# A change to a kernel

A Trainium2 kernel in Tile for eight cores. Each change is traced through the code before it is run; then its result is given, and at the end why.

## The inputs

From the reference program:

~~~python
kernel_name = 'mk_adaln_d1_jaxref_r4_593f93'
~~~

The reference program's inputs, by name, type and shape, before any split over the cores:

~~~text
L0_attn_hidden_states: bfloat16 [4, 512, 512]
L0_attn_q_w: bfloat16 [512, 512]
L0_attn_q_b: bfloat16 [512]
L0_attn_k_w: bfloat16 [512, 512]
L0_attn_k_b: bfloat16 [512]
L0_attn_v_w: bfloat16 [512, 512]
L0_attn_v_b: bfloat16 [512]
L0_attn_o_w: bfloat16 [512, 512]
L0_attn_o_b: bfloat16 [512]
L0_ffn_W1: bfloat16 [2048, 512]
L0_ffn_W2: bfloat16 [512, 2048]
L0_ffn_W3: bfloat16 [2048, 512]
L0_c: bfloat16 [4, 512]
L0_wmod: bfloat16 [512, 3072]
~~~

## The kernel

This version passes the check below.

~~~python
import ml_dtypes
import numpy as np
import concourse.bass as bass
import concourse.tile as tile
from concourse import mybir
BF = mybir.dt.bfloat16
F32 = mybir.dt.float32
ACTF = mybir.ActivationFunctionType
OP = mybir.AluOpType
P = 128
ALL = ("core_a", "core_b", "hbm")
def input_shard_spec():
    return {
        "L0_attn_hidden_states": (("core_a", "core_b"), "hbm", None),
        "L0_attn_q_w": (ALL, None),
        "L0_attn_k_w": (ALL, None),
        "L0_attn_v_w": (ALL, None),
        "L0_attn_o_w": (ALL, None),
        "L0_ffn_W1": (ALL, None),
        "L0_ffn_W2": (ALL, None),
        "L0_ffn_W3": (ALL, None),
        "L0_wmod": (None, ALL),
    }
def _hadamard(n):
    h = np.ones((1, 1))
    while h.shape[0] < n:
        h = np.block([[h, h], [h, -h]])
    return h
def _consts():
    c = np.zeros((P, 3 * P), np.float32)
    c[:, 0:P] = np.eye(P)
    c[:, P : 2 * P] = np.kron(np.eye(8), _hadamard(16))
    c[:, 2 * P : 3 * P] = _hadamard(P)
    return c.astype(ml_dtypes.bfloat16)
def kernel(tc: tile.TileContext, ins: dict, outs: list) -> None:
    nc = tc.nc
    ET = mybir.EngineType
    with tc.manual_schedule(engines={ET.PE, ET.Activation, ET.DVE, ET.Pool, ET.SP}):
        _body(tc, nc, ins, outs)
def _body(tc, nc, ins, outs):
    out = outs[0]
    x_in = ins["L0_attn_hidden_states"][:, :, :].flatten_outer_dims()
    cst_d = nc.inline_tensor(_consts(), name="cst")
    groups = [list(range(8))]
    V, S, PE = nc.vector, nc.scalar, nc.tensor
    def after(inst, dep):
        tc.add_manual_dep(
            inst.ins,
            dep.ins.name,
            mybir.DependencyInfo(mybir.DependencyClass.Sync, mybir.DependencyReason.DATA),
            reason="late load",
        )
    with tc.sbuf_pool(name="sb", bufs=1) as sb, tc.psum_pool(name="ps", bufs=1) as ps:
        def T(shape, dt, name):
            return sb.tile(shape, dt, name=name)
        def tp(shape):
            return ps.tile(shape, BF, name="tp", tag="tp", bufs=2)
        def mm(shape):
            return ps.tile(shape, F32, name="mm", tag="mm", bufs=6)
        identt = T([P, P], BF, "identt")
        cst = T([P, 2 * P], BF, "cst")
        wk = T([64, 512], BF, "wk")
        wv = T([64, 512], BF, "wv")
        wqo = T([P, 512], BF, "wqo")
        w1 = T([P, 2, 512], BF, "w1")
        w3 = T([P, 2, 512], BF, "w3")
        w2 = T([P, 8, P], BF, "w2")
        wm = T([P, 4, 384], BF, "wm")
        xt = T([P, 2, 512], BF, "xt")
        ct = T([4, 512], BF, "ct")
        qb4 = T([4, P], BF, "qb4")
        kb1 = T([1, 512], BF, "kb1")
        ob1 = T([1, 512], BF, "ob1")
        vbb = T([P, 512], BF, "vbb")
        nc.sync.dma_start(out=wk[:], in_=ins["L0_attn_k_w"][:, :])
        S.dma_start(out=ct[:], in_=ins["L0_c"][:, :])
        nc.sync.dma_start(out=wm[:], in_=ins["L0_wmod"][:, :].rearrange("(k p) c -> p k c", p=P))
        S.dma_start(out=identt[:], in_=cst_d[:, 0:P])
        nc.sync.dma_start(out=xt[:], in_=x_in.rearrange("(t p) d -> p t d", p=P))
        nc.sync.dma_start(out=wv[:], in_=ins["L0_attn_v_w"][:, :])
        nc.sync.dma_start(out=wqo[0:64, :], in_=ins["L0_attn_q_w"][:, :])
        nc.sync.dma_start(out=wqo[64:128, :], in_=ins["L0_attn_o_w"][:, :])
        nc.sync.dma_start(out=kb1[:], in_=ins["L0_attn_k_b"][:].rearrange("(k p) -> k p", k=1))
        nc.sync.dma_start(out=qb4[:], in_=ins["L0_attn_q_b"][:].rearrange("(k p) -> k p", p=P))
        nc.sync.dma_start(out=ob1[:], in_=ins["L0_attn_o_b"][:].rearrange("(k p) -> k p", k=1))
        ident = identt[:]
        bdh = cst[:, 0:P]
        h128 = cst[:, P : 2 * P]
        ones = T([1, P], BF, "ones")
        V.memset(ones[:], 1.0)
        tiny = T([1, 2], F32, "tiny")
        V.memset(tiny[:], 0.0)
        nhalf = T([P, 2], F32, "nhalf")
        V.memset(nhalf[:], -0.5)
        vaug = T([P, 2, 16, 33], BF, "vaug")
        V.memset(vaug[:, :, :, 32:33], 1.0)
        bd = T([P, 4, 4, 33], BF, "bd")
        V.memset(bd[:], 0.0)
        batch = V.snap(V.partition_id() // 2)
        wkT_l = T([P, 4, 64], BF, "wkT_l")
        wvT_l = T([P, 4, 64], BF, "wvT_l")
        wqoT_l = T([P, 2, 4, 64], BF, "wqoT_l")
        w13T_l = [[T([P, 4, P], BF, f"w13T_l{a}{w}") for w in range(2)] for a in range(2)]
        w2T_l = T([P, 16, 64], BF, "w2T_l")
        mod_l = T([P, 3, 4], F32, "mod_l")
        kv_l = T([P, 4, 33], BF, "kv_l")
        ych = [(0, 0, 512), (1, 0, 256), (1, 256, 512)]
        y_l = [T([P, hi - lo], BF, f"y_l{c}") for c, (t, lo, hi) in enumerate(ych)]
        wkT = T([P, 8, 4, 64], BF, "wkT")
        wvT = T([P, 8, 4, 64], BF, "wvT")
        wqT = T([P, 4, 8, 64], BF, "wqT")
        woT = T([P, 8, 4, 64], BF, "woT")
        w13T = [[T([P, 8, 4, P], BF, f"w13T{a}{w}") for w in range(2)] for a in range(2)]
        w2T = T([P, 8, 16, 64], BF, "w2T")
        mod_g = T([P, 8, 3, 4], F32, "mod_g")
        kv_g = T([P, 8, 4, 33], BF, "kv_g")
        y_g = [T([P, 8, hi - lo], BF, f"y_g{c}") for c, (t, lo, hi) in enumerate(ych)]
        with tc.collective(
            replica_groups=groups,
            shared_outs=[t[:] for t in (wkT, wvT, wqT, woT, *w13T[0], *w13T[1], w2T, mod_g, kv_g, *y_g)],
            sems=14,
        ) as cc:
            sems = iter(cc.sems)
            def gather(dst, src, pat):
                s = next(sems)
                inc = cc.remote_dma_broadcast_einops(dst[:], src, remote_sem=s, repeat=pat)
                cc.wait_inc(s, inc, acquire=[dst[:]])
            def copy(eng, dst, src):
                return (V.tensor_copy if eng == 0 else S.copy)(dst, src)
            def prep4(nat, rows, dst, eng):
                pt = tp([P, 4, rows])
                for i in range(4):
                    PE.transpose(pt[:, i, :], nat[:, i * P : (i + 1) * P], ident[0:rows, 0:rows])
                src = pt[:] if len(dst.shape) == 3 else pt[:].rearrange("p a (w c) -> p w a c", w=2)
                return copy(eng, dst, src)
            prep4(wk, 64, wkT_l[:], 0)
            gather(wkT, wkT_l[:], "R p a b -> S p R a b")
            sc = T([4, 512], BF, "sc")
            S.activation(sc[:], ct[:], ACTF.Silu)
            S.activation(tiny[:, 1:2], tiny[:, 0:1], ACTF.Exp)
            scT = T([P, 4, 4], BF, "scT")
            pt = tp([P, 4, 4])
            for k in range(4):
                PE.transpose(pt[:, k, :], sc[:, k * P : (k + 1) * P], ident[0:4, 0:4])
            early = copy(0, scT[:], pt[:])
            pm = mm([P, 3, 4])
            for j in range(3):
                for k in range(4):
                    PE.matmul(pm[:, j, :], wm[:, k, j * P : (j + 1) * P], scT[:, k, :], start=(k == 0), stop=(k == 3))
            copy(1, mod_l[:], pm[:])
            gather(mod_g, mod_l[:], "R p a b -> S p R a b")
            d = nc.sync.dma_start(out=w1[:], in_=ins["L0_ffn_W1"][:, :].rearrange("(a p) i -> p a i", p=P))
            after(d, early)
            prep4(wv, 64, wvT_l[:], 1)
            st1 = T([P, 2, 6], F32, "st1")
            mv1 = T([P, 2, 2], F32, "mv1")
            rs1 = T([P, 2], F32, "rs1")
            n1 = T([P, 2, 512], BF, "n1")
            def ln_stat(src, t, st, mv, rs):
                V.bn_stats(st[:, t, :], src)
                V.bn_aggr(mv[:, t, :], st[:, t, :])
                V.tensor_scalar(rs[:, t : t + 1], mv[:, t, 1:2], 1e-5, None, OP.add)
                nc.gpsimd.tensor_tensor(rs[:, t : t + 1], rs[:, t : t + 1], nhalf[:, t : t + 1], OP.pow)
            def ln_apply(src, dst, t, mv, rs):
                V.tensor_scalar(dst[:, t, :], src, mv[:, t, 0:1], rs[:, t : t + 1], OP.subtract, OP.mult)
            for t in range(2):
                ln_stat(xt[:, t, :], t, st1, mv1, rs1)
            gather(wvT, wvT_l[:], "R p a b -> S p R a b")
            for t in range(2):
                ln_apply(xt[:, t, :], n1, t, mv1, rs1)
            prep4(wqo, P, wqoT_l[:], 1)
            gather(wqT, wqoT_l[:, 0], "R p a c -> S p a R c")
            gather(woT, wqoT_l[:, 1], "R p a c -> S p R a c")
            mod = T([P, 24], F32, "mod")
            mg = mod_g[:].rearrange("p r j b -> p (r j) b")
            V.tensor_copy(mod[:], mg[:, :, bass.ds(batch, 1)].rearrange("p a b -> p (a b)"))
            modv = mod[:].rearrange("p (c i) -> p c i", c=6)
            sc1 = T([P, 2, 4], F32, "sc1")
            V.tensor_scalar(sc1[:], modv[:, 1:5:3, :], 1.0, None, OP.add)
            def make_hT(n_, t, dst, shift_c, which):
                pt = tp([P, 4, P])
                for i in range(4):
                    PE.transpose(pt[:, i, :], n_[:, t, i * P : (i + 1) * P], ident)
                last = None
                for i in range(4):
                    s, b = sc1[:, which, i : i + 1], modv[:, shift_c, i : i + 1]
                    o = dst[:, i, t * P : (t + 1) * P]
                    if i % 2 == 1:
                        last = S.activation(o, pt[:, i, :], ACTF.Identity, bias=b, scale=s)
                    else:
                        V.tensor_scalar(o, pt[:, i, :], s, b, OP.mult, OP.add)
                return last
            hT = T([P, 4, 256], BF, "hT")
            make_hT(n1, 0, hT, 0, 0)
            late = make_hT(n1, 1, hT, 0, 0)
            for dst, src in (
                (vbb[:], ins["L0_attn_v_b"][:].partition_broadcast(P)),
                (w3[:], ins["L0_ffn_W3"][:, :].rearrange("(a p) i -> p a i", p=P)),
                (cst[:], cst_d[:, P : 3 * P]),
                (w2[:], ins["L0_ffn_W2"][:, :].flatten().rearrange("(g p f) -> p g f", p=P, f=P)),
            ):
                after(nc.sync.dma_start(out=dst, in_=src), late)
            kp = T([P, 2, 512], BF, "kp")
            ke = T([P, 2, 512], BF, "ke")
            pks = []
            for t in range(2):
                pk = mm([P, 512])
                pks.append(pk)
                PE.matmul(pk[:], ones[:], kb1[:], start=True, stop=False)
                for i in range(4):
                    PE.matmul(pk[:], hT[:, i, t * P : (t + 1) * P], wkT[:, :, i, :], start=False, stop=(i == 3))
                S.activation(ke[:, t, :], pk[:], ACTF.Relu, scale=-1.0)
                S.activation(ke[:, t, :], ke[:, t, :], ACTF.Exp, scale=-1.0)
            for t in range(2):
                pv = mm([P, 512])
                for i in range(4):
                    PE.matmul(pv[:], hT[:, i, t * P : (t + 1) * P], wvT[:, :, i, :], start=(i == 0), stop=(i == 3))
                V.scalar_tensor_tensor(kp[:, t, :], pks[t][:], 1.0, ke[:, t, :], OP.add, OP.max)
                V.tensor_tensor(vaug[:, t, :, 0:32], pv[:].rearrange("p (h e) -> p h e", e=32), vbb[:].rearrange("p (h e) -> p h e", e=32), OP.add)
            qbc = T([P, 2, 4], F32, "qbc")
            pt = tp([P, 4])
            PE.transpose(pt[:], qb4[:], ident[0:4, 0:4])
            V.tensor_scalar(qbc[:, 0, :], pt[:], -1.0, None, OP.mult)
            V.tensor_scalar(qbc[:, 1, :], pt[:], 1.0, None, OP.add)
            qpT = T([P, 4, 256], BF, "qpT")
            qe = T([P, 4, 256], BF, "qe")
            pqs = {}
            def q_mm(m):
                pq = pqs[m] = mm([P, 256])
                for i in range(4):
                    PE.matmul(pq[:], wqT[:, i, 2 * m : 2 * m + 2, :].rearrange("p r c -> p (r c)"), hT[:, i, :], start=(i == 0), stop=(i == 3))
            def q_evac(m):
                pq = pqs[m]
                S.activation(qe[:, m, :], pq[:], ACTF.Relu, bias=qbc[:, 0, m : m + 1], scale=-1.0)
                S.activation(qe[:, m, :], qe[:, m, :], ACTF.Exp, scale=-1.0)
                V.scalar_tensor_tensor(qpT[:, m, :], pq[:], qbc[:, 1, m : m + 1], qe[:, m, :], OP.add, OP.max)
            q_mm(0)
            q_mm(1)
            pkv = [mm([P, 2, 132]) for _ in range(2)]
            for g in range(4):
                for t in range(2):
                    PE.matmul(pkv[g // 2][:, g % 2, :], kp[:, t, g * P : (g + 1) * P], vaug[:, t, 4 * g : 4 * g + 4, :], start=(t == 0), stop=(t == 1))
            for j in range(4):
                sl = slice(32 * j, 32 * j + 32)
                for hf in range(2):
                    copy(hf, kv_l[sl, 2 * hf : 2 * hf + 2, :], pkv[hf][sl, :, 33 * j : 33 * j + 33])
            gather(kv_g, kv_l[:], "R p a b -> S p R a b")
            q_mm(2)
            q_evac(0)
            q_mm(3)
            q_evac(1)
            gsel = T([P, 2, 4], F32, "gsel")
            gabs = T([P, 2, 4], F32, "gabs")
            gcol = T([P, 4, 4], BF, "gcol")
            ginv = T([P, 4], F32, "ginv")
            gm = modv[:, 2:6:3, :]
            V.tensor_scalar(gsel[:], gm, 0.0, 0.5, OP.is_ge, OP.subtract)
            V.scalar_tensor_tensor(gabs[:], gm, -1.0, gm, OP.mult, OP.max)
            V.tensor_scalar(gabs[:], gabs[:], 0.25, 2.0, OP.max, OP.mult)
            V.tensor_tensor(gcol[:, 0:2, :], gsel[:], gabs[:], OP.mult)
            V.tensor_copy(ginv[:], gcol[:, 1, :])
            V.reciprocal(ginv[:], ginv[:])
            V.tensor_copy(gcol[:, 2, :], ginv[:])
            V.tensor_tensor(gcol[:, 3, :], ginv[:], gcol[:, 2, :], OP.subtract)
            gbc = [T([P, 512], BF if n == 0 else F32, f"gbc{n}") for n in range(3)]
            def gate(n):
                pg = mm([P, 512])
                cols = (n,) if n < 2 else (2, 3)
                for i in range(4):
                    for c in cols:
                        PE.matmul(pg[:, i * P : (i + 1) * P], gcol[:, c, i : i + 1].to_broadcast([P, P]), ident, start=(c == cols[0]), stop=(c == cols[-1]))
                S.copy(gbc[n][:], pg[:])
            gate(0)
            q_evac(2)
            q_evac(3)
            S.activation(tiny[:, 1:2], tiny[:, 0:1], ACTF.Silu)
            gob = T([1, 512], BF, "gob")
            V.tensor_tensor(gob[:], gbc[0][0:1, :], ob1[:], OP.mult)
            wos = T([P, 4, 8, 64], BF, "wos")
            for a in range(2):
                for w, nat in enumerate((w1, w3)):
                    prep4(nat[:, a, :], P, w13T_l[a][w][:], 1)
                    gather(w13T[a][w], w13T_l[a][w][:], "R p a b -> S p R a b")
                    V.tensor_tensor(wos[:, 2 * a + w], woT[:, :, 2 * a + w, :], gbc[0][:].rearrange("p (r c) -> p r c", c=64), OP.mult)
            kvv = kv_g[:].rearrange("p (b s) g e -> p b s g e", s=2)
            for j in range(4):
                sl = slice(32 * j, 32 * j + 32)
                pair = [kvv[sl, bass.ds(batch, 1), s, :, :].rearrange("p b g e -> p (b g) e") for s in range(2)]
                V.tensor_tensor(bd[sl, :, j, :], pair[0], pair[1], OP.add)
            at = T([P, 2, 512], BF, "at")
            atT = T([P, 4, 256], BF, "atT")
            zr = T([P, 2, 16], F32, "zr")
            pas = []
            for t in range(2):
                for hf in range(2):
                    pa = mm([P, 8, 33])
                    pas.append(pa)
                    for g in range(2):
                        gg = 2 * hf + g
                        PE.matmul(pa[:, 4 * g : 4 * g + 4, :], qpT[:, gg, t * P : (t + 1) * P], bd[:, gg, :, :], start=True, stop=True)
            po = [mm([P, 512]) for _ in range(2)]
            for t in range(2):
                PE.matmul(po[t][:], ident, xt[:, t, :], start=True, stop=False)
                PE.matmul(po[t][:], ones[:], gob[:], start=False, stop=False)
            for t in range(2):
                pt = tp([P, 4, P])
                for hf in range(2):
                    pa = pas[2 * t + hf]
                    z = zr[:, t, 8 * hf : 8 * hf + 8]
                    V.tensor_scalar(z, pa[:, :, 32], 1e-6, None, OP.add)
                    V.reciprocal(z, z)
                    V.tensor_tensor(
                        at[:, t, 256 * hf : 256 * hf + 256].rearrange("p (h e) -> p h e", e=32),
                        pa[:, :, 0:32],
                        z.unsqueeze(2).to_broadcast([P, 8, 32]),
                        OP.mult,
                    )
                    for i in (2 * hf, 2 * hf + 1):
                        PE.transpose(pt[:, i, :], at[:, t, i * P : (i + 1) * P], ident)
                S.copy(atT[:, :, t * P : (t + 1) * P], pt[:])
                for i in range(4):
                    PE.matmul(po[t][:], atT[:, i, t * P : (t + 1) * P], wos[:, i], start=False, stop=(i == 3))
            n2 = T([P, 2, 512], BF, "n2")
            st2 = T([P, 2, 6], F32, "st2")
            mv2 = T([P, 2, 2], F32, "mv2")
            rs2 = T([P, 2], F32, "rs2")
            nm2 = T([P, 1], F32, "nm2")
            h2T = T([P, 4, 256], BF, "h2T")
            for t in range(2):
                ln_stat(po[t][:], t, st2, mv2, rs2)
            ln_apply(po[0][:], n2, 0, mv2, rs2)
            V.scalar_tensor_tensor(nm2[:], mv2[:, 1, 0:1], -1.0, rs2[:, 1:2], OP.mult, OP.mult)
            S.activation(n2[:, 1, :], po[1][:], ACTF.Identity, bias=nm2[:], scale=rs2[:, 1:2])
            u = T([P, 1024], BF, "u")
            for c in range(2):
                pu = mm([P, 512])
                for g in range(4):
                    PE.matmul(pu[:, g * P : (g + 1) * P], w2[:, 4 * c + g, :], bdh, start=True, stop=True)
                if c == 0:
                    make_hT(n2, 0, h2T, 3, 1)
                    make_hT(n2, 1, h2T, 3, 1)
                copy(c, u[:, 512 * c : 512 * c + 512], pu[:])
            gate(1)
            gate(2)
            x2g = T([P, 2, 512], BF, "x2g")
            for t in range(2):
                V.tensor_tensor(x2g[:, t, :], po[t][:], gbc[2][:], OP.mult)
            hid = T([P, 16, 256], BF, "hid")
            sl_ = [T([P, 256], BF, f"silu{i}") for i in range(3)]
            order = [(a, r) for a in range(2) for r in range(8)]
            for n, (a, r) in enumerate(order):
                j = 2 * r + a
                pu = mm([P, 2, 256])
                for w in range(2):
                    for i in range(4):
                        PE.matmul(pu[:, w, :], w13T[a][w][:, r, i, :], h2T[:, i, :], start=(i == 0), stop=(i == 3))
                s = sl_[n % 3]
                S.activation(s[:], pu[:, 0, :], ACTF.Silu)
                V.tensor_tensor(hid[:, j, :], s[:], pu[:, 1, :], OP.mult)
                if n < 2:
                    c = n
                    pw = mm([P, 32, 16])
                    PE.matmul(pw[:], h128, u[:, 512 * c : 512 * c + 512], start=True, stop=True)
                    o = w2T_l[:].rearrange("p h d -> p d h")[:, 32 * c : 32 * c + 32, :]
                    S.mul(o, pw[:], 2048.0 ** -0.5)
                if n == 2:
                    gather(w2T, w2T_l[:], "R p a b -> S p R a b")
            acc = [mm([P, 512]) for _ in range(2)]
            for c, (t, lo, hi) in enumerate(ych):
                PE.matmul(acc[t][:, lo:hi], ident, x2g[:, t, lo:hi], start=True, stop=False)
                for n, (a, r) in enumerate(order):
                    j = 2 * r + a
                    PE.matmul(acc[t][:, lo:hi], hid[:, j, t * P : (t + 1) * P], w2T[:, lo // 64 : hi // 64, j, :], start=False, stop=(n == 15))
                V.tensor_tensor(y_l[c][:], acc[t][:, lo:hi], gbc[1][:, lo:hi], OP.mult)
                gather(y_g[c], y_l[c][:], "R p a -> S p R a")
        ov = out[:, :, :].flatten_outer_dims().rearrange("(r t p) d -> t p r d", t=2, p=P)
        for c, (t, lo, hi) in enumerate(ych):
            nc.sync.dma_start(out=ov[t][:, :, lo:hi], in_=y_g[c][:])
~~~

## The check

Each version is built for the chip and then run in the instruction-level simulator with its race detector on. The run must end, and the outputs must be finite and agree with the reference within bounds. A version can fail by a data race, a semaphore race, a deadlock, NaN or inf, wrong values, a read of memory that it has not written, or a refusal by the build. The simulator fills memory that was never written with NaN and refuses most reads of bytes that still belong to an earlier tile. Tile gives a tile its slot at its first write; tiles of one tag take their slots in the order in which the code first writes them, while other ready work may be reordered; a deadlock over slots is found when the kernel is built. The race detector takes semaphore waits and drains, with what follows from them, as order. Queue order serves between TensorE's matmuls and transposes, except in the row-tile case below; on another engine it does not order a compute instruction's write after an earlier compute instruction's read, whatever the distance. It also counts as data races, when nothing orders them, two engines on one PSUM bank and 32-partition quadrant, reads included; two matmuls from different row tiles of one tiling mode into one bank and quadrant; and two Pool instructions in which different Q7 cores both read or both write the same 16 partitions, the cores being counted from each operand's start partition. A wait on an engine's compute instruction covers its earlier compute instructions. Most reads of SBUF or PSUM bytes last written under another tensor's name are refused, padding included.

## Change 1, to the kernel above

~~~diff
--- before.py
+++ after.py
@@ -54,9 +54,11 @@
         def T(shape, dt, name):
             return sb.tile(shape, dt, name=name)
         def tp(shape):
-            return ps.tile(shape, BF, name="tp", tag="tp", bufs=2)
+            return ps.tile(shape, BF, name="mm", tag="mm", bufs=6)
         def mm(shape):
             return ps.tile(shape, F32, name="mm", tag="mm", bufs=6)
+        def res(shape):
+            return ps.tile(shape, F32, name="res", tag="res", bufs=2)
         identt = T([P, P], BF, "identt")
         cst = T([P, 2 * P], BF, "cst")
         wk = T([64, 512], BF, "wk")
@@ -73,9 +75,9 @@
         ob1 = T([1, 512], BF, "ob1")
         vbb = T([P, 512], BF, "vbb")
         nc.sync.dma_start(out=wk[:], in_=ins["L0_attn_k_w"][:, :])
-        S.dma_start(out=ct[:], in_=ins["L0_c"][:, :])
+        S.dma_start(out=identt[:], in_=cst_d[:, 0:P])
+        nc.sync.dma_start(out=ct[:], in_=ins["L0_c"][:, :])
         nc.sync.dma_start(out=wm[:], in_=ins["L0_wmod"][:, :].rearrange("(k p) c -> p k c", p=P))
-        S.dma_start(out=identt[:], in_=cst_d[:, 0:P])
         nc.sync.dma_start(out=xt[:], in_=x_in.rearrange("(t p) d -> p t d", p=P))
         nc.sync.dma_start(out=wv[:], in_=ins["L0_attn_v_w"][:, :])
         nc.sync.dma_start(out=wqo[0:64, :], in_=ins["L0_attn_q_w"][:, :])
@@ -90,12 +92,15 @@
         V.memset(ones[:], 1.0)
         tiny = T([1, 2], F32, "tiny")
         V.memset(tiny[:], 0.0)
+        warm = T([P, 512], BF, "warm")
+        V.memset(warm[:], 0.0)
         nhalf = T([P, 2], F32, "nhalf")
         V.memset(nhalf[:], -0.5)
         vaug = T([P, 2, 16, 33], BF, "vaug")
         V.memset(vaug[:, :, :, 32:33], 1.0)
         bd = T([P, 4, 4, 33], BF, "bd")
         V.memset(bd[:], 0.0)
+        S.activation(tiny[:, 1:2], tiny[:, 0:1], ACTF.Silu)
         batch = V.snap(V.partition_id() // 2)
         wkT_l = T([P, 4, 64], BF, "wkT_l")
         wvT_l = T([P, 4, 64], BF, "wvT_l")
@@ -133,6 +138,11 @@
                     PE.transpose(pt[:, i, :], nat[:, i * P : (i + 1) * P], ident[0:rows, 0:rows])
                 src = pt[:] if len(dst.shape) == 3 else pt[:].rearrange("p a (w c) -> p w a c", w=2)
                 return copy(eng, dst, src)
+            def fill(n):
+                pf = mm([P, 512])
+                for _ in range(n):
+                    PE.matmul(pf[:], warm[:, 0:P], warm[:], start=True, stop=True)
+            fill(4)
             prep4(wk, 64, wkT_l[:], 0)
             gather(wkT, wkT_l[:], "R p a b -> S p R a b")
             sc = T([4, 512], BF, "sc")
@@ -143,14 +153,13 @@
             for k in range(4):
                 PE.transpose(pt[:, k, :], sc[:, k * P : (k + 1) * P], ident[0:4, 0:4])
             early = copy(0, scT[:], pt[:])
+            fill(2)
             pm = mm([P, 3, 4])
             for j in range(3):
                 for k in range(4):
                     PE.matmul(pm[:, j, :], wm[:, k, j * P : (j + 1) * P], scT[:, k, :], start=(k == 0), stop=(k == 3))
             copy(1, mod_l[:], pm[:])
             gather(mod_g, mod_l[:], "R p a b -> S p R a b")
-            d = nc.sync.dma_start(out=w1[:], in_=ins["L0_ffn_W1"][:, :].rearrange("(a p) i -> p a i", p=P))
-            after(d, early)
             prep4(wv, 64, wvT_l[:], 1)
             st1 = T([P, 2, 6], F32, "st1")
             mv1 = T([P, 2, 2], F32, "mv1")
@@ -162,12 +171,14 @@
                 V.tensor_scalar(rs[:, t : t + 1], mv[:, t, 1:2], 1e-5, None, OP.add)
                 nc.gpsimd.tensor_tensor(rs[:, t : t + 1], rs[:, t : t + 1], nhalf[:, t : t + 1], OP.pow)
             def ln_apply(src, dst, t, mv, rs):
-                V.tensor_scalar(dst[:, t, :], src, mv[:, t, 0:1], rs[:, t : t + 1], OP.subtract, OP.mult)
+                return V.tensor_scalar(dst[:, t, :], src, mv[:, t, 0:1], rs[:, t : t + 1], OP.subtract, OP.mult)
             for t in range(2):
                 ln_stat(xt[:, t, :], t, st1, mv1, rs1)
             gather(wvT, wvT_l[:], "R p a b -> S p R a b")
-            for t in range(2):
-                ln_apply(xt[:, t, :], n1, t, mv1, rs1)
+            early = ln_apply(xt[:, 0, :], n1, 0, mv1, rs1)
+            ln_apply(xt[:, 1, :], n1, 1, mv1, rs1)
+            d = nc.sync.dma_start(out=w1[:], in_=ins["L0_ffn_W1"][:, :].rearrange("(a p) i -> p a i", p=P))
+            after(d, early)
             prep4(wqo, P, wqoT_l[:], 1)
             gather(wqT, wqoT_l[:, 0], "R p a c -> S p a R c")
             gather(woT, wqoT_l[:, 1], "R p a c -> S p R a c")
@@ -178,21 +189,24 @@
             sc1 = T([P, 2, 4], F32, "sc1")
             V.tensor_scalar(sc1[:], modv[:, 1:5:3, :], 1.0, None, OP.add)
             def make_hT(n_, t, dst, shift_c, which):
-                pt = tp([P, 4, P])
-                for i in range(4):
-                    PE.transpose(pt[:, i, :], n_[:, t, i * P : (i + 1) * P], ident)
+                pts = [tp([P, 2 + t, P]), tp([P, 2 - t, P])]
+                for i in range(4):
+                    b_ = i >= 2 + t
+                    PE.transpose(pts[b_][:, i - b_ * (2 + t), :], n_[:, t, i * P : (i + 1) * P], ident)
                 last = None
                 for i in range(4):
                     s, b = sc1[:, which, i : i + 1], modv[:, shift_c, i : i + 1]
                     o = dst[:, i, t * P : (t + 1) * P]
-                    if i % 2 == 1:
-                        last = S.activation(o, pt[:, i, :], ACTF.Identity, bias=b, scale=s)
+                    if i >= 2 + t:
+                        last = S.activation(o, pts[1][:, i - 2 - t, :], ACTF.Identity, bias=b, scale=s)
                     else:
-                        V.tensor_scalar(o, pt[:, i, :], s, b, OP.mult, OP.add)
+                        V.tensor_scalar(o, pts[0][:, i, :], s, b, OP.mult, OP.add)
                 return last
+            fill(4)
             hT = T([P, 4, 256], BF, "hT")
             make_hT(n1, 0, hT, 0, 0)
             late = make_hT(n1, 1, hT, 0, 0)
+            fill(1)
             for dst, src in (
                 (vbb[:], ins["L0_attn_v_b"][:].partition_broadcast(P)),
                 (w3[:], ins["L0_ffn_W3"][:, :].rearrange("(a p) i -> p a i", p=P)),
@@ -200,6 +214,19 @@
                 (w2[:], ins["L0_ffn_W2"][:, :].flatten().rearrange("(g p f) -> p g f", p=P, f=P)),
             ):
                 after(nc.sync.dma_start(out=dst, in_=src), late)
+            gsel = T([P, 2, 4], F32, "gsel")
+            gabs = T([P, 2, 4], F32, "gabs")
+            gcol = T([P, 4, 4], BF, "gcol")
+            ginv = T([P, 4], F32, "ginv")
+            gm = modv[:, 2:6:3, :]
+            V.tensor_scalar(gsel[:], gm, 0.0, 0.5, OP.is_ge, OP.subtract)
+            V.scalar_tensor_tensor(gabs[:], gm, -1.0, gm, OP.mult, OP.max)
+            V.tensor_scalar(gabs[:], gabs[:], 0.25, 2.0, OP.max, OP.mult)
+            V.tensor_tensor(gcol[:, 0:2, :], gsel[:], gabs[:], OP.mult)
+            V.tensor_copy(ginv[:], gcol[:, 1, :])
+            V.reciprocal(ginv[:], ginv[:])
+            V.tensor_copy(gcol[:, 2, :], ginv[:])
+            V.tensor_tensor(gcol[:, 3, :], ginv[:], gcol[:, 2, :], OP.subtract)
             kp = T([P, 2, 512], BF, "kp")
             ke = T([P, 2, 512], BF, "ke")
             pks = []
@@ -217,11 +244,6 @@
                     PE.matmul(pv[:], hT[:, i, t * P : (t + 1) * P], wvT[:, :, i, :], start=(i == 0), stop=(i == 3))
                 V.scalar_tensor_tensor(kp[:, t, :], pks[t][:], 1.0, ke[:, t, :], OP.add, OP.max)
                 V.tensor_tensor(vaug[:, t, :, 0:32], pv[:].rearrange("p (h e) -> p h e", e=32), vbb[:].rearrange("p (h e) -> p h e", e=32), OP.add)
-            qbc = T([P, 2, 4], F32, "qbc")
-            pt = tp([P, 4])
-            PE.transpose(pt[:], qb4[:], ident[0:4, 0:4])
-            V.tensor_scalar(qbc[:, 0, :], pt[:], -1.0, None, OP.mult)
-            V.tensor_scalar(qbc[:, 1, :], pt[:], 1.0, None, OP.add)
             qpT = T([P, 4, 256], BF, "qpT")
             qe = T([P, 4, 256], BF, "qe")
             pqs = {}
@@ -234,6 +256,11 @@
                 S.activation(qe[:, m, :], pq[:], ACTF.Relu, bias=qbc[:, 0, m : m + 1], scale=-1.0)
                 S.activation(qe[:, m, :], qe[:, m, :], ACTF.Exp, scale=-1.0)
                 V.scalar_tensor_tensor(qpT[:, m, :], pq[:], qbc[:, 1, m : m + 1], qe[:, m, :], OP.add, OP.max)
+            qbc = T([P, 2, 4], F32, "qbc")
+            pt = tp([P, 4])
+            PE.transpose(pt[:], qb4[:], ident[0:4, 0:4])
+            V.tensor_scalar(qbc[:, 0, :], pt[:], -1.0, None, OP.mult)
+            V.tensor_scalar(qbc[:, 1, :], pt[:], 1.0, None, OP.add)
             q_mm(0)
             q_mm(1)
             pkv = [mm([P, 2, 132]) for _ in range(2)]
@@ -249,19 +276,6 @@
             q_evac(0)
             q_mm(3)
             q_evac(1)
-            gsel = T([P, 2, 4], F32, "gsel")
-            gabs = T([P, 2, 4], F32, "gabs")
-            gcol = T([P, 4, 4], BF, "gcol")
-            ginv = T([P, 4], F32, "ginv")
-            gm = modv[:, 2:6:3, :]
-            V.tensor_scalar(gsel[:], gm, 0.0, 0.5, OP.is_ge, OP.subtract)
-            V.scalar_tensor_tensor(gabs[:], gm, -1.0, gm, OP.mult, OP.max)
-            V.tensor_scalar(gabs[:], gabs[:], 0.25, 2.0, OP.max, OP.mult)
-            V.tensor_tensor(gcol[:, 0:2, :], gsel[:], gabs[:], OP.mult)
-            V.tensor_copy(ginv[:], gcol[:, 1, :])
-            V.reciprocal(ginv[:], ginv[:])
-            V.tensor_copy(gcol[:, 2, :], ginv[:])
-            V.tensor_tensor(gcol[:, 3, :], ginv[:], gcol[:, 2, :], OP.subtract)
             gbc = [T([P, 512], BF if n == 0 else F32, f"gbc{n}") for n in range(3)]
             def gate(n):
                 pg = mm([P, 512])
@@ -277,11 +291,15 @@
             gob = T([1, 512], BF, "gob")
             V.tensor_tensor(gob[:], gbc[0][0:1, :], ob1[:], OP.mult)
             wos = T([P, 4, 8, 64], BF, "wos")
+            def wos_scale(i):
+                V.tensor_tensor(wos[:, i], woT[:, :, i, :], gbc[0][:].rearrange("p (r c) -> p r c", c=64), OP.mult)
             for a in range(2):
                 for w, nat in enumerate((w1, w3)):
                     prep4(nat[:, a, :], P, w13T_l[a][w][:], 1)
                     gather(w13T[a][w], w13T_l[a][w][:], "R p a b -> S p R a b")
-                    V.tensor_tensor(wos[:, 2 * a + w], woT[:, :, 2 * a + w, :], gbc[0][:].rearrange("p (r c) -> p r c", c=64), OP.mult)
+            for i in range(4):
+                wos_scale(i)
+            fill(2)
             kvv = kv_g[:].rearrange("p (b s) g e -> p b s g e", s=2)
             for j in range(4):
                 sl = slice(32 * j, 32 * j + 32)
@@ -298,17 +316,21 @@
                     for g in range(2):
                         gg = 2 * hf + g
                         PE.matmul(pa[:, 4 * g : 4 * g + 4, :], qpT[:, gg, t * P : (t + 1) * P], bd[:, gg, :, :], start=True, stop=True)
-            po = [mm([P, 512]) for _ in range(2)]
+            po = [res([P, 512]) for _ in range(2)]
             for t in range(2):
                 PE.matmul(po[t][:], ident, xt[:, t, :], start=True, stop=False)
                 PE.matmul(po[t][:], ones[:], gob[:], start=False, stop=False)
             for t in range(2):
                 pt = tp([P, 4, P])
+                for hf in range(2):
+                    V.tensor_scalar(zr[:, t, 8 * hf : 8 * hf + 8], pas[2 * t + hf][:, :, 32], 1e-6, None, OP.add)
+                for hf in range(2):
+                    z = zr[:, t, 8 * hf : 8 * hf + 8]
+                    V.reciprocal(z, z)
+                fill(2)
                 for hf in range(2):
                     pa = pas[2 * t + hf]
                     z = zr[:, t, 8 * hf : 8 * hf + 8]
-                    V.tensor_scalar(z, pa[:, :, 32], 1e-6, None, OP.add)
-                    V.reciprocal(z, z)
                     V.tensor_tensor(
                         at[:, t, 256 * hf : 256 * hf + 256].rearrange("p (h e) -> p h e", e=32),
                         pa[:, :, 0:32],
@@ -318,6 +340,7 @@
                     for i in (2 * hf, 2 * hf + 1):
                         PE.transpose(pt[:, i, :], at[:, t, i * P : (i + 1) * P], ident)
                 S.copy(atT[:, :, t * P : (t + 1) * P], pt[:])
+                fill(2)
                 for i in range(4):
                     PE.matmul(po[t][:], atT[:, i, t * P : (t + 1) * P], wos[:, i], start=False, stop=(i == 3))
             n2 = T([P, 2, 512], BF, "n2")
@@ -332,19 +355,16 @@
             V.scalar_tensor_tensor(nm2[:], mv2[:, 1, 0:1], -1.0, rs2[:, 1:2], OP.mult, OP.mult)
             S.activation(n2[:, 1, :], po[1][:], ACTF.Identity, bias=nm2[:], scale=rs2[:, 1:2])
             u = T([P, 1024], BF, "u")
+            x2g = T([P, 2, 512], BF, "x2g")
+            pus = [mm([P, 512]) for _ in range(2)]
             for c in range(2):
-                pu = mm([P, 512])
                 for g in range(4):
-                    PE.matmul(pu[:, g * P : (g + 1) * P], w2[:, 4 * c + g, :], bdh, start=True, stop=True)
-                if c == 0:
-                    make_hT(n2, 0, h2T, 3, 1)
-                    make_hT(n2, 1, h2T, 3, 1)
-                copy(c, u[:, 512 * c : 512 * c + 512], pu[:])
-            gate(1)
-            gate(2)
-            x2g = T([P, 2, 512], BF, "x2g")
-            for t in range(2):
-                V.tensor_tensor(x2g[:, t, :], po[t][:], gbc[2][:], OP.mult)
+                    PE.matmul(pus[c][:, g * P : (g + 1) * P], w2[:, 4 * c + g, :], bdh, start=True, stop=True)
+            S.copy(u[:, 0:512], pus[0][:])
+            fill(4)
+            make_hT(n2, 0, h2T, 3, 1)
+            make_hT(n2, 1, h2T, 3, 1)
+            fill(2)
             hid = T([P, 16, 256], BF, "hid")
             sl_ = [T([P, 256], BF, f"silu{i}") for i in range(3)]
             order = [(a, r) for a in range(2) for r in range(8)]
@@ -357,15 +377,22 @@
                 s = sl_[n % 3]
                 S.activation(s[:], pu[:, 0, :], ACTF.Silu)
                 V.tensor_tensor(hid[:, j, :], s[:], pu[:, 1, :], OP.mult)
-                if n < 2:
-                    c = n
+                if n == 0:
+                    S.copy(u[:, 512:1024], pus[1][:])
+                    gate(1)
+                if n == 3:
+                    gate(2)
+                if n in (4, 5):
+                    V.tensor_tensor(x2g[:, n - 4, :], po[n - 4][:], gbc[2][:], OP.mult)
+                if n in (1, 2):
+                    c = n - 1
                     pw = mm([P, 32, 16])
                     PE.matmul(pw[:], h128, u[:, 512 * c : 512 * c + 512], start=True, stop=True)
                     o = w2T_l[:].rearrange("p h d -> p d h")[:, 32 * c : 32 * c + 32, :]
                     S.mul(o, pw[:], 2048.0 ** -0.5)
-                if n == 2:
+                if n == 3:
                     gather(w2T, w2T_l[:], "R p a b -> S p R a b")
-            acc = [mm([P, 512]) for _ in range(2)]
+            acc = [res([P, 512]) for _ in range(2)]
             for c, (t, lo, hi) in enumerate(ych):
                 PE.matmul(acc[t][:, lo:hi], ident, x2g[:, t, lo:hi], start=True, stop=False)
                 for n, (a, r) in enumerate(order):
~~~

### Trace

1. The hunks, in order.
 - `tp` moves to tag `mm` (bufs=6); a new tag `res` has two banks.
 - `ct` moves to the sync queue, and `identt` goes first on the scalar queue.
 - New `warm` [128,512] BF tile with memset, and an early Silu on `tiny`.
 - `fill(n)` runs n matmuls into one unread `mm` tile; nine call sites, two of them inside the two-trip attention loop.
 - The `w1` load moves behind the first `ln_apply`, which now returns its instruction.
 - `make_hT` splits its transposes over two tiles, `[P,2+t,P]` and `[P,2-t,P]`.
 - The `gsel`…`gcol` block moves up; `qbc` moves a little down.
 - `wos` scaling moves behind the four gathers.
 - `po` and `acc` use `res`; the `zr` work is regrouped.
 - The two `pu` tiles become the list `pus`; the second copy to `u`, `gate(1)`, `gate(2)` and the `x2g` products move into the hidden loop, and `pw` and the `w2T` gather shift within it.

2. PSUM space. Before: 2 + 6 banks. After: `mm` 6 + `res` 2 = 8 banks. The largest tile is 512 fp32 = 2 KiB; the BF tiles take at most 4×128×2 = 1 KiB. The Trainium skill gives eight 2 KiB banks per partition, so it fits exactly.

3. BF and F32 tiles share slots. Could a reader meet bytes of an earlier tile? `prep4` reads `pt[:]` after all four transposes; `pm` is read over [P,3,4], which 12 matmuls wrote; `qbc` reads [P,4], fully transposed. Both helpers use name "mm". Accumulating tiles open with `start=True`, which clears the bits of the bank, so stale bits from a transpose do not matter. That closes the question.

4. `fill`: `PE.matmul(pf[:], warm[:, 0:P], warm[:], start=True, stop=True)`. K=128, M=128, N=512, all BF to F32: legal. `V.memset(warm[:], 0.0)` is the earlier writer. The repeated writes are all TensorE on one row tile, ordered by issue. The tile is released after its last matmul, with no reader.

5. `make_hT` indices. t=0: the tiles hold 2 and 2; i=0,1 go to pts[0][0,1], i=2,3 to pts[1][0,1]. t=1: they hold 3 and 1; i=0..2 go to pts[0], and i=3 to pts[1][3-3=0]. Vector reads `pts[0][:, i, :]` for i<2+t, Scalar reads `i-2-t`. Every index is in range and each bank has one reading engine. `last` is set in both cases, so `late` is an instruction.

6. Loads. `early = ln_apply(...)` needs `xt`, already issued on sync, plus `mv1` and `rs1`. Neither depends on `w1`. The sync queue therefore cannot wait on its own later entry. `w1` is first read by `prep4` after `gate(0)`, with Tile tracking the write.

7. Moved Vector work. `gm` reads `mod`, which is copied from `mod_g` above. `gcol` is written before `gate(0)`. `gbc` is allocated before use. `qbc` precedes the first `q_evac(0)`. `wos_scale(i)` for i=0..3 covers all of `wos[:, i]`, as 2a+w did.

8. Slots through attention, counted as if each new tile took the place of the sixth before it. pk0=1, pk1=2, pv0=3, pv1=4, qbc=5, pq0=6, pq1=7, pkv=8,9, pq2=10, pq3=11, gate0=12, four prep4=13–16, fill=17, pas=18–21. Gate0 needs pq0, read in `q_evac(0)`; the preps need pq1, pkv and pq2, all evacuated before. In t=0 the fill writes first (22), then pt (23), then fill (24), which needs pas[0], read already in `at`. In t=1: fill 25 (pas[1]), pt 26 (pas[2], read before the transpose of that `at`), fill 27 (pas[3], read). No cycle.

9. The next stretch: pus0=28, pus1=29, fill=30, hT tiles=31–34, fill(2)=35. Tile 34 would replace pus0, copied just before by `S.copy(u[:, 0:512], pus[0][:])`. Would 35 need pus1? Its reader, `S.copy(u[:, 512:1024], pus[1][:])`, stands in trip n=0 behind `S.activation(s[:], pu[:, 0, :], ...)`, whose matmuls stand behind fill 35 on TensorE. Under strict rotation that is a cycle.

10. Is the replacement strict? Slots come from a pool of free ones, and a tag's tiles only share them. When 35 is written, pus1 holds one slot; fill 30 has no reader and is free after its fourth matmul, and the hT tiles free after their readers, all earlier in the code. So five of six slots can become free without pus1. The cycle in step 9 rests on rotation, which the printed lines do not show. It remains a residual risk.

11. Hidden loop under the free pool. n=0: pu, then the pus1 copy and gate(1). n=1: `pw` reads u[0:512]. n=2: `pw` reads u[512:1024], written at n=0. n=3: gate(2), and the gather of `w2T_l`, both halves written. n=4,5: `x2g` reads po[0], po[1] and `gbc[2]`. At n=15 only pu and its readers remain. At most a few tiles are live at once.

12. `res`: po[0], po[1], then acc[0], acc[1]. Their last readers are `x2g` at n=4 and n=5, before the acc matmuls, which need `x2g` anyway. In acc[1] the second start clears bits after columns 0–255 finished accumulating; clearing leaves data. Vector's read of those columns and the next matmul group are kept apart by the bank dependency.

13. `zr`: two adds, two reciprocals, then the products, each slice written before reading; dependencies on Vector are tracked. `tiny` receives one more Scalar write after its memset. `warm` adds 1 KiB per partition and the split adds no SBUF. No gather is added, so the 14 semaphores still match 14 gathers.

14. Weighing: indices, values, space and semaphores close. The riskiest access is the fill before the hidden loop while pus1 is held; the line that closes it is allocation from free slots, with fill 30 and the hT tiles releasable first. A slot deadlock is the only failure left with any weight. The forecast is a pass.

Verdict before the run: it passes the check (chance of passing: 73 in 100).

### Result

The version passed the check.

## Why change 1 passed

A near version read memory that it had not written, or went out of bounds:

~~~text
concourse.bass_interp.WorkerFailure: Worker process crashed during simulation: 1 (exit code 1), 2 (exit code 1), 5 (exit code 1), 8 (exit code 1)
Worker 1 raised RuntimeError: Attempt to read data for sbuf tensor wos_399 (id: 76) accessed memory that's uninitialized
(The other workers' errors are in this exception's `raised`, and on stderr.)
~~~

From that version to this one:

~~~diff
--- before.py
+++ after.py
@@ -298,6 +298,6 @@
                     prep4(nat[:, a, :], P, w13T_l[a][w][:], 1)
                     gather(w13T[a][w], w13T_l[a][w][:], "R p a b -> S p R a b")
-            wos_scale(0)
-            wos_scale(1)
+            for i in range(4):
+                wos_scale(i)
             fill(2)
             kvv = kv_g[:].rearrange("p (b s) g e -> p b s g e", s=2)
@@ -341,5 +341,4 @@
                         PE.transpose(pt[:, i, :], at[:, t, i * P : (i + 1) * P], ident)
                 S.copy(atT[:, :, t * P : (t + 1) * P], pt[:])
-                wos_scale(2 + t)
                 fill(2)
                 for i in range(4):
~~~

The place most easily broken is the split of the `wos` scaling from the gather loop. The change removes the in-loop line that wrote `wos[:, 2 * a + w]` and puts the work in `wos_scale(i)`. The consumer `PE.matmul(po[t][:], atT[:, i, t * P : (t + 1) * P], wos[:, i], start=False, stop=(i == 3))` reads all four slices, i = 0 to 3, already in trip t=0. The loop `for i in range(4): wos_scale(i)` stands before the attention loop, so every slice has its writer earlier in the code, and Tile's tracked dependency then holds TensorE until Vector has written.

The near version called only `wos_scale(0)` and `wos_scale(1)` there and `wos_scale(2 + t)` inside the loop. In t=0 that writes slice 2, while slice 3 is written only in t=1, after the t=0 matmul with i=3 was traced. A read traced before its writer has nothing to wait for. The simulator's message names `wos_399` as uninitialized; it names no instruction, but that matmul is the only instruction in the code that reads `wos`.

The rule comes from the message and the stated check: a matmul's read of bytes never written is refused.

On a chip. No chip run of this version is shown, and a pass in the simulator leaves that open.

The trace in hindsight. Step 7 decided it: "`wos_scale(i)` for i=0..3 covers all of `wos[:, i]`", although it did not state that t=0 already reads slice 3. Step 14 ranked another access, the fill while pus1 is held, as riskiest. The pass settles the doubt of steps 9 and 10: no deadlock over slots arose at the build. Step 10 rested on slots coming from a pool of free ones, and the pass agrees with it. Step 12's "columns 0–255 finished accumulating; clearing leaves data" holds, because TensorE order keeps the second start behind the first group.

To carry over. When per-slice writes are moved out of one loop and partly into a later one, check that every slice the first trip of the consumer reads is written earlier in the code, not merely by the last trip.
